# A change to a kernel

A Trainium2 kernel in raw Bass. Each change is traced through the code before it is run; then its result is given, and at the end why.

## The inputs

From the reference program:

~~~python
kernel_name = 'mk_xattn_ffn_d1_seqx_r4_e6dd6f'
~~~

The reference program's inputs, by name, type and shape:

~~~text
x: float32 [32, 128, 512]
ctx_2048: float32 [32, 128, 512]
mask_Bx1xSxS_fk0: float32 [32, 1, 128, 128]
L0_xattn_Wq: float32 [512, 512]
L0_xattn_Wk: float32 [512, 512]
L0_xattn_Wv: float32 [512, 512]
L0_xattn_Wo: float32 [512, 512]
L0_xattn_gate: float32 [1, 32, 1, 1]
L0_ffn_router_w: float32 [8, 512]
L0_ffn_w1: float32 [8, 704, 512]
L0_ffn_w2: float32 [8, 512, 352]
~~~

## The kernel

This version passes the check below. Parts that the changes do not touch are left out, as marked.

~~~python
from contextlib import ExitStack
import numpy as np
import concourse.bass as bass
from concourse import mybir
F32, F32R, F16 = mybir.dt.float32, mybir.dt.float32r, mybir.dt.float16
BF16, I32, U32 = mybir.dt.bfloat16, mybir.dt.int32, mybir.dt.uint32
ALU, ACT, AX = mybir.AluOpType, mybir.ActivationFunctionType, mybir.AxisListType
P = 128
NB = 32
T = NB * P
D = 512
NC_ = D // P
NH = 32
HD = D // NH
NE = 8
F = 352
FCH = [(0, 128), (128, 128), (256, 96)]
WS = 64.0
YS = 16.0
EPS = 1e-5
# ... lines 21 to 26 stand in the diff
TERMS = ((0, 0), (0, 1), (1, 0))
class Batch:
    def __init__(self, it, off, unroll=2):
        self.it, self.off, self.unroll = it, off, unroll
        self.n = unroll * it + off
        self.par = off % 2
    def shift(self, d):
        return Batch(self.it, self.off + d, self.unroll)
    def use(self, buffers):
        return self.unroll // buffers * self.it + self.off // buffers
class Event:
    def __init__(self, sem, per=1):
        self.sem, self.per = sem, per
    def at(self, batch, k=None):
        value = self.per * batch.n + (self.per if k is None else k)
        return max(value, 0) if isinstance(value, int) else value
# ... lines 43 to 47 left out
    def at(self, batch):
        value = 16 * batch.use(len(self.sems)) + 16
        return max(value, 0) if isinstance(value, int) else value
def attention_phase(nc, ctx, dram, keep):
    def sb(name, shape, dt):
        return ctx.enter_context(nc.sbuf_tensor(name, shape, dt))
    def ps(name, shape, dt):
        return ctx.enter_context(nc.psum_tensor(name, shape, dt))
    def ev(name, per=1):
        return Event(keep["semaphores"].enter_context(nc.semaphore(name)), per)
    def ld(name, n):
        return Loaded([keep["semaphores"].enter_context(nc.semaphore(f"{name}{k}")) for k in range(n)])
    w1s, count, ident16, held = keep["w1s"], keep["count"], keep["ident16"], keep["held"]
    entry, tab = keep["entry"], keep["tab"]
    wst = keep["wst"]
    iot, slot, tiles, ends, ex, begin, valid, at, exi, ati = keep["slots"]
    wts = keep["qkv"] + [sb("w_o", [P, NC_, 2, D], F16)]
    wq, wk, wv, wo = wts
    identr = sb("identr", [P, P], F32R)
# ... lines 67 to 73 stand in the diff
    xin = sb("xin", [P, 2, D], F32)
    xres = sb("xres", [P, 2, D], F32)
    cin = sb("cin", [P, D], F32)
    msk = sb("msk", [P, 2, P], F32)
    mskp = sb("mskp", [P, 2, 2, P], F32R)
    stat = sb("stat", [P, 2, 8], F32)
    mv = sb("mv", [P, 2, 4], F32)
    mhalf = sb("mhalf", [P, 1], F32)
    scale = sb("scale", [P, 1], F32)
    xcs = sb("xcs", [P, 2, D], F16)
    xT = sb("xT", [P, 2, NC_, P], F16)
    cT = sb("cT", [P, 2, NC_, P], F16)
    t1 = sb("t1", [P, D], F32)
    t2 = sb("t2", [P, D], F32)
    qs = sb("qs", [P, NH, 4, HD], F16)
    ks = sb("ks", [P, NH, 4, HD], F16)
    aks = sb("aks", [P, NH, 4, HD], F16)
    qz = sb("qz", [P, PAIRS, 2, P], F16)
    kk = sb("kk", [P, 2, PAIRS, P], F16)
    kst, akst = kk[:, 0], kk[:, 1]
    vv = sb("vv", [P, 2, 2, NH, VW], F32)
    mx = sb("mx", [P, 2, NH], F32)
    mr = sb("mr", [P, 2, NH], F32)
# ... lines 97 to 103 stand in the diff
    x2 = sb("x2", [P, D], F32)
    ohs = sb("ohs", [P, 2, D], F16)
    hT = sb("hT", [P, 2, NC_, P], F16)
    rwf = sb("rwf", [P, NC_, NE], F32)
    rw = sb("rw", [P, NC_, 2, NE], F16)
    lg = sb("lg", [P, NE], F32)
    top = sb("top", [P, 8], F32)
    key = sb("key", [P, 2, NE], F32)
    lowest = sb("lowest", [P, 2], F32)
    gap = sb("gap", [P, 4], F32)
    w2nd = sb("w2nd", [P, 1], F32)
    iota8 = sb("iota8", [P, NE], F32)
    ebase = sb("ebase", [P, NE], F32)
    oh = sb("oh", [P, 2, NE], F32)
    sel = sb("sel", [P, NE], BF16)
    unsel = sb("unsel", [P, NE], F32)
    wsel = sb("wsel", [P, NE], F32)
    tok = sb("tok", [P, 2], F32)
    pos = sb("pos", [P, NE], F32)
# ... lines 123 to 129 stand in the diff
    def half(bank):
        return bank[:, :].bitcast(F16).rearrange("p (a n) -> p a n", a=8)
    x_in, c_in, m_in, w_in = ld("x_in", 2), ld("c_in", 1), ld("m_in", 2), ld("w_in", 1)
    out_st, h2_st = ld("out_st", 1), ld("h2_st", 1)
    list_st, list_held = ev("list_st", 16 * NE), ev("list_held")
    const_in, wt_in = ld("const_in", 1), [ld(f"wt_in{k}", 1) for k in range(4)]
    pool_c, dve_c, act_c = ev("pool_c"), ev("dve_c"), ev("act_c")
    iot_d = ev("iot_d")
    wt_hi, wt_lo = ev("wt_hi"), ev("wt_lo")
    x_part = ev("x_part", 2)
    x_ve, x_rs, x_kept, x_n = (ev(n) for n in ("x_ve", "x_rs", "x_kept", "x_n"))
    x_hi, x_lo, x_tp, x_T = ev("x_hi"), ev("x_lo"), ev("x_tp"), ev("x_T")
    c_hi, c_lo, c_tp, c_T = ev("c_hi"), ev("c_lo"), ev("c_tp"), ev("c_T")
    ak_p, av_p, q_p, k_p, v_p = (ev(n) for n in ("ak_p", "av_p", "q_p", "k_p", "v_p"))
    ak_hi, ak_lo, av_v, v_v = ev("ak_hi"), ev("ak_lo"), ev("av_v"), ev("v_v")
    q_t1, q_t2, q_r, q_hi, q_lo = (ev(n) for n in ("q_t1", "q_t2", "q_r", "q_hi", "q_lo"))
    k_t1, k_t2, k_r, k_hi, k_lo = (ev(n) for n in ("k_t1", "k_t2", "k_r", "k_hi", "k_lo"))
    m_hi, m_lo = ev("m_hi"), ev("m_lo")
    w_sc, w_hi, w_lo = ev("w_sc"), ev("w_hi"), ev("w_lo")
    stk_t, stk_o = ev("stk_t", GROUPS), ev("stk_o", GROUPS)
# ... lines 150 to 155 stand in the diff
    h_ve, h_rs, h_n, h_hi, h_lo = (ev(n) for n in ("h_ve", "h_rs", "h_n", "h_hi", "h_lo"))
    h_tp, h_T, r_p, r_lg = (ev(n) for n in ("h_tp", "h_T", "r_p", "r_lg"))
    r_pick = ev("r_pick", 10)
    r_gap, r_ex, r_weigh = ev("r_gap"), ev("r_ex"), ev("r_weigh", 4)
    r_sel, r_un, r_row = (ev(n) for n in ("r_sel", "r_un", "r_row"))
    f_p, f_c, f_pos, f_cnt, f_step = ev("f_p"), ev("f_c"), ev("f_pos"), ev("f_cnt"), ev("f_step", 4)
    block = ctx.enter_context(nc.Block())
    A0 = Batch(0, 0)
    def walk(eng, step, first, last):
        def near(b, lacks):
            step(b, *(None if d in lacks else b.shift(d) for d in (-2, -1, 1, 2)))
# ... lines 167 to 177 left out
    def heads(t):
        return t[:, :].rearrange("p (h d) -> p h d", d=HD)
    def twice(t):
        return heads(t).unsqueeze(2).to_broadcast([P, NH, 2, HD])
    def slice_of(n, part):
        return w1s[:, bass.ds(n.n, 1), part, :].rearrange("p a n -> p (a n)")
    def m_bank():
        return md[0][:, :].bitcast(BF16)[:, 0:2 * P].rearrange(
            "p (a n) -> p a n", a=2)
    @block.sync
    def _(sp):
        def load_x(n):
# ... lines 190 to 192 left out
            sp.dma_start(xin[:, n.par, :], source).then_inc(x_in.sem(n), 16)
# ... lines 194 to 197 left out
        def load_m(n):
# ... lines 199 to 201 left out
            sp.dma_start(msk[:, n.par, :], source).then_inc(m_in.sem(n), 16)
# ... lines 203 to 213 left out
        for k, n in enumerate((0, 1, 2, 3)):
            stage = keep["stage"](n)
            sp.dma_start(stage, dram["w"][n]).then_inc(wt_in[n].sems[0], 16)
            if k == 0:
# ... lines 218 to 221 left out
                sp.dma_start(tg[:, :], dram["gate"].to_broadcast([P, NH])).then_inc(const_in.sems[0], 16)
# ... lines 223 to 246 left out
    def _(pool):
        marks = [0]
        def const(ins):
            ins.then_inc(pool_c.sem, 1)
            marks[0] += 1
            pool.wait_ge(pool_c.sem, marks[0])
        const(pool.memset(mhalf[:, :], -0.5))
        const(pool.memset(held[:, 2:4], 1.0))
        const(pool.memset(scale[:, :], WS))
        const(pool.memset(identf[:, :], 1.0))
        const(pool.affine_select(out=identf[:, :], in_=identf[:, :], compare_op=ALU.is_equal, fill=0.0,
                                 base=0, pattern=[[-1, P]], channel_multiplier=1))
# ... lines 259 to 265 stand in the diff
            const(pool.affine_select(out=hsel[:, :], in_=hsel[:, :], compare_op=ALU.not_equal, fill=1.0,
                                     base=-NH * part, pattern=[[-1, NH]], channel_multiplier=1))
        const(pool.iota(posi[:, 0:NE], pattern=[[1, NE]], base=0, channel_multiplier=0))
        const(pool.tensor_copy(iota8[:, :], posi[:, 0:NE]))
        const(pool.iota(posi[:, 0:1], pattern=[[1, 1]], base=0, channel_multiplier=1))
        const(pool.tensor_copy(tok[:, 0:1], posi[:, 0:1]))
        const(pool.tensor_scalar(tok[:, 1:2], tok[:, 0:1], -1.0, float(T - 1), ALU.mult, ALU.add))
        const(pool.tensor_scalar(ebase[:, :], iota8[:, :], float(T), None, ALU.mult))
        const(pool.memset(count[:, :], 0.0))
        def stage_a(n):
            pool.wait_ge(x_ve.sem, x_ve.at(n))
            pool.tensor_tensor(mv[:, 0, 3:4], mv[:, 0, 2:3], mhalf[:, :], ALU.pow).then_inc(x_rs.sem, 1)
        def x_low(n):
            pool.wait_ge(x_hi.sem, x_hi.at(n))
            pool.tensor_tensor(xcs[:, 1, :], nat[:, :], xcs[:, 0, :], ALU.subtract).then_inc(x_lo.sem, 1)
        def keep_x(n):
            pool.wait_ge(x_in.sem(n), x_in.at(n))
            pool.wait_ge(x_2.sem, x_2.at(n.shift(-2)))
            one = held[:, 2:3].to_broadcast([P, D])
            pool.tensor_tensor(xres[:, n.par, :], xin[:, n.par, :], one, ALU.mult).then_inc(x_kept.sem, 1)
        def rotate(n, e1, e2, er, eh, el, high, rest):
            pool.wait_ge(e1.sem, e1.at(n))
            pool.wait_ge(e2.sem, e2.at(n))
            pool.tensor_tensor(t1[:, :], t1[:, :], t2[:, :], ALU.add).then_inc(er.sem, 1)
# ... lines 290 to 304 left out
                stage_a(m)
                x_low(m)
            if c:
                enter_lists(c)
        def w_slice(n):
            pool.wait_ge(w_in.sem(n), w_in.at(n))
            by = scale[:, :].to_broadcast([P, 2 * F])
            pool.tensor_tensor(wst[:, :], wst[:, :], by, ALU.mult).then_inc(w_sc.sem, 1)
            pool.wait_ge(w_hi.sem, w_hi.at(n))
            pool.wait_ge(w_sc.sem, w_sc.at(n))
            pool.tensor_tensor(slice_of(n, 1), wst[:, :], slice_of(n, 0),
# ... lines 316 to 322 stand in the diff
            pool.tensor_tensor(mv[:, 1, 3:4], mv[:, 1, 2:3], mhalf[:, :], ALU.pow).then_inc(h_rs.sem, 1)
        def enter_lists(n):
            pool.wait_ge(f_pos.sem, f_pos.at(n))
            pool.wait_ge(r_row.sem, r_row.at(n))
            pool.wait_ge(list_held.sem, list_held.at(n.shift(-1)))
            pool.tensor_tensor(held[:, 1:2], held[:, 2:3], held[:, 2:3], ALU.add).then_inc(list_held.sem, 1)
            for e in range(NE):
                pool.indirect_dma_start(
                    out=dram["lists"], out_offset=bass.IndirectOffsetOnAxis(ap=posi[:, e:e + 1], axis=0),
                    in_=row[:, e, :], in_offset=None).then_inc(list_st.sem, 16)
        def first(n):
# ... lines 334 to 349 left out
    def _(act):
        def x_high(n):
            act.wait_ge(x_n.sem, x_n.at(n))
            act.wait_ge(c_tp.sem, c_tp.at(n.shift(-1)))
            act.activation(xcs[:, 0, :], nat[:, :], ACT.Copy).then_inc(x_hi.sem, 1)
        def ctx_hi(n):
            act.wait_ge(c_in.sem(n), c_in.at(n))
            act.wait_ge(x_tp.sem, x_tp.at(n))
            act.activation(xcs[:, 0, :], cin[:, :], ACT.Copy).then_inc(c_hi.sem, 1)
        act.wait_ge(const_in.sem(A0), const_in.at(A0.shift(2)))
        act.activation(tg[:, :], tg[:, :], ACT.Tanh).then_inc(act_c.sem, 1)
        for k, n in enumerate((0, 1, 2, 3)):
            act.wait_ge(wt_in[n].sem(A0), wt_in[n].at(A0))
            act.activation(wts[n][:, :, 0, :], keep["stage"](n), ACT.Copy, scale=WS).then_inc(wt_hi.sem, 1)
# ... lines 364 to 366 left out
        act.activation(rw[:, :, 0, :], rwf[:, :, :], ACT.Copy, scale=WS).then_inc(act_c.sem, 1)
        def x_turned(n):
            act.wait_ge(x_tp.sem, x_tp.at(n))
            act.wait_ge(v_p.sem, v_p.at(n.shift(-1)))
            act.activation(xT[:, :, :, :].rearrange("p a c n -> p (a c) n"), half(ma[0]),
                           ACT.Copy).then_inc(x_T.sem, 1)
        def ctx_turned(n):
            act.wait_ge(c_tp.sem, c_tp.at(n))
            act.wait_ge(av_p.sem, av_p.at(n.shift(-1)))
            act.activation(cT[:, :, :, :].rearrange("p a c n -> p (a c) n"), half(ma[0]),
                           ACT.Copy).then_inc(c_T.sem, 1)
        def ak_high(n):
            act.wait_ge(ak_p.sem, ak_p.at(n))
            act.wait_ge(stk_t.sem, stk_t.at(n.shift(-1)))
            act.activation(aks[:, :, 0:4:2, :], twice(ma[1]), ACT.Copy, scale=1 / WS).then_inc(ak_hi.sem, 1)
        def adapter_values(n):
            act.wait_ge(av_p.sem, av_p.at(n))
            act.wait_ge(av_pe.sem, av_pe.at(n.shift(-2)))
            act.activation(vv[:, n.par, 1, :, 0:HD], heads(ma[1]), ACT.Copy, scale=1 / WS).then_inc(av_v.sem, 1)
        def mask_hi(n):
            act.wait_ge(m_in.sem(n), m_in.at(n))
            act.wait_ge(t_pe.sem, t_pe.at(n.shift(-2)))
            act.activation(mskp[:, n.par, 0, :], msk[:, n.par, :], ACT.Copy).then_inc(m_hi.sem, 1)
        def q_high(n):
            act.wait_ge(q_r.sem, q_r.at(n))
            act.wait_ge(stk_t.sem, stk_t.at(n.shift(-1)))
            act.activation(qs[:, :, 0:2, :], twice(t1), ACT.Copy).then_inc(q_hi.sem, 1)
        def k_high(n):
            act.wait_ge(k_r.sem, k_r.at(n))
            act.wait_ge(stk_t.sem, stk_t.at(n.shift(-1)))
            act.activation(ks[:, :, 0:4:2, :], twice(t1), ACT.Copy).then_inc(k_hi.sem, 1)
        def own_values(n):
            act.wait_ge(v_p.sem, v_p.at(n))
            act.wait_ge(av_pe.sem, av_pe.at(n.shift(-2)))
            act.activation(vv[:, n.par, 0, :, 0:HD], heads(ma[0]), ACT.Copy, scale=1 / WS).then_inc(v_v.sem, 1)
        def stack_out(n, g):
            act.wait_ge(t_pe.sem, t_pe.at(n.shift(-1), 2 * g + 2))
            act.wait_ge(stk_t.sem, stk_t.at(n, g + 1))
            bank, pairs = half(ma[g % 2]), slice(2 * g, 2 * g + 2)
            for j in range(2):
                r = slice(64 * j, 64 * j + 64)
                act.activation(qz[r, pairs, j, :], bank[r, 0:2], ACT.Copy)
            keys = bank[:, 2:6].rearrange("p (k a) n -> p k a n", k=2)
            act.activation(kk[:, :, pairs, :], keys, ACT.Copy).then_inc(stk_o.sem, 1)
        def exps(n, u):
            path = u % 2
# ... lines 413 to 418 stand in the diff
        def out_hi(n):
            act.wait_ge(n_o.sem, n_o.at(n))
            act.wait_ge(h_tp.sem, h_tp.at(n.shift(-1)))
            act.wait_ge(h2_st.sem(n.shift(-1)), h2_st.at(n.shift(-1)))
            act.activation(ohs[:, 0, :], nat[:, :], ACT.Copy).then_inc(o_hi.sem, 1)
        def out_T(n):
            act.wait_ge(o_tp.sem, o_tp.at(n))
            act.wait_ge(o_p.sem, o_p.at(n.shift(-1)))
            act.activation(oT[:, :, :, :].rearrange("p a c n -> p (a c) n"), half(md[0]),
                           ACT.Copy).then_inc(o_T.sem, 1)
        def h_high(n):
            act.wait_ge(h_n.sem, h_n.at(n))
            act.wait_ge(o_tp.sem, o_tp.at(n))
            act.activation(ohs[:, 0, :], nat[:, :], ACT.Copy).then_inc(h_hi.sem, 1)
        def h_transposed(n):
            act.wait_ge(h_tp.sem, h_tp.at(n))
            act.wait_ge(r_p.sem, r_p.at(n.shift(-1)))
            act.activation(hT[:, :, :, :].rearrange("p a c n -> p (a c) n"), half(md[0]), ACT.Copy).then_inc(h_T.sem, 1)
        def router_exp(n):
            act.wait_ge(r_gap.sem, r_gap.at(n))
            act.activation(gap[:, 1:2], gap[:, 0:1], ACT.Exp, scale=1 / WS).then_inc(r_ex.sem, 1)
# ... lines 440 to 445 stand in the diff
                        mask_hi(n)
                    w_slice(b)
                if u == 1 and d:
                    out_hi(d)
                if u == 2 and n:
                    q_high(n)
                if u == 2 and c:
                    router_exp(c)
                if u == 3 and n:
                    ctx_turned(n)
                if u == 3 and d:
                    out_T(d)
                if u == 4 and n:
                    k_high(n)
                if u == 5 and d:
                    h_high(d)
                if u == 6 and n:
                    ak_high(n)
                if u == 7 and d:
                    h_transposed(d)
                if u == 11 and m:
# ... lines 467 to 472 stand in the diff
            if m:
                x_turned(m)
        def first(n):
            mask_hi(n)
            x_turned(n)
            ctx_hi(n)
            q_high(n)
            ctx_turned(n)
            k_high(n)
            ak_high(n)
            x_high(n.shift(1))
# ... lines 484 to 497 left out
    def _(dve):
# ... lines 499 to 501 left out
        def mask_lo(n):
            dve.wait_ge(m_hi.sem, m_hi.at(n))
            dve.tensor_tensor(mskp[:, n.par, 1, :], msk[:, n.par, :], mskp[:, n.par, 0, :].bitcast(F32),
                              ALU.subtract).then_inc(m_lo.sem, 1)
        def x_low(n):
            dve.wait_ge(x_hi.sem, x_hi.at(n))
            dve.tensor_tensor(xcs[:, 1, :], nat[:, :], xcs[:, 0, :], ALU.subtract).then_inc(x_lo.sem, 1)
        def stats_x(n):
            dve.wait_ge(x_in.sem(n), x_in.at(n))
            dve.bn_stats(stat[:, 0, 0:6], xin[:, n.par, :]).then_inc(x_part.sem, 1)
            dve.wait_ge(x_part.sem, x_part.at(n, 1))
            dve.memset(held[:, 0:1], 0.0)
            dve.bn_aggr(mv[:, 0, 0:2], stat[:, 0, 0:6]).then_inc(x_part.sem, 1)
            dve.wait_ge(x_part.sem, x_part.at(n, 2))
            dve.tensor_scalar(mv[:, 0, 2:3], mv[:, 0, 1:2], EPS, None, ALU.add).then_inc(x_ve.sem, 1)
        def norm_x(n):
            dve.wait_ge(x_rs.sem, x_rs.at(n))
            dve.wait_ge(h_hi.sem, h_hi.at(n.shift(-3)))
            dve.wait_ge(h_lo.sem, h_lo.at(n.shift(-3)))
            dve.tensor_scalar(nat[:, :], xin[:, n.par, :], mv[:, 0, 0:1], mv[:, 0, 3:4], ALU.subtract,
# ... lines 522 to 527 stand in the diff
        for k, n in enumerate((0, 1, 2, 3)):
            if k == 0:
                stats_x(A0)
                norm_x(A0)
            if k == 1:
                x_low(A0)
                mask_lo(A0)
            dve.wait_ge(wt_hi.sem, k + 1)
            dve.scalar_tensor_tensor(out=wts[n][:, :, 1, :], in0=keep["stage"](n), scalar=WS,
                                     in1=wts[n][:, :, 0, :], op0=ALU.mult, op1=ALU.subtract).then_inc(wt_lo.sem, 1)
        dve.wait_ge(act_c.sem, 2)
        dve.scalar_tensor_tensor(out=rw[:, :, 1, :], in0=rwf[:, :, :], scalar=WS, in1=rw[:, :, 0, :],
                                 op0=ALU.mult, op1=ALU.subtract).then_inc(dve_c.sem, 1)
        dve.wait_ge(const_in.sem(A0), const_in.at(A0.shift(2)))
        def ak_low(n):
            dve.wait_ge(ak_hi.sem, ak_hi.at(n))
            for j in range(2):
                i = dve.scalar_tensor_tensor(out=aks[:, :, 2 * j + 1, :], in0=heads(ma[1]), scalar=1 / WS,
                                             in1=aks[:, :, 0, :], op0=ALU.mult, op1=ALU.subtract)
            i.then_inc(ak_lo.sem, 1)
        def rotate(n, tab, bank, proj, e1, e2, free):
            dve.wait_ge(proj.sem, proj.at(n))
            free()
            cos = rope[:, tab, :].unsqueeze(1).to_broadcast([P, NH, HD])
            dve.tensor_tensor(heads(t1), heads(bank), cos, ALU.mult).then_inc(e1.sem, 1)
            for j in range(2):
                a, z = slice(8 * j, 8 * j + 8), slice(8 - 8 * j, 16 - 8 * j)
                sin = rope[:, tab + 1, a].unsqueeze(1).to_broadcast([P, NH, HD // 2])
                i = dve.tensor_tensor(heads(t2)[:, :, a], heads(bank)[:, :, z], sin, ALU.mult)
# ... lines 557 to 562 left out
        def rotate_k(n):
            def free():
                dve.wait_ge(q_lo.sem, q_lo.at(n))
                dve.wait_ge(q_hi.sem, q_hi.at(n))
            rotate(n, 2, ma[1], k_p, k_t1, k_t2, free)
        def maxima(n, g):
            dve.wait_ge(s_pe.sem, s_pe.at(n, g + 1))
            dve.wait_ge(s_own.sem, s_own.at(n, g))
            dve.tensor_reduce(mx[:, 1, 4 * g:4 * g + 4], sm[1][:, :, :], AX.X, ALU.max).then_inc(s_ad.sem, 1)
            for j in range(4):
                h = 4 * g + j
                i = dve.tensor_tensor_reduce(sm[0][:, j, :], sm[0][:, j, :], msk[:, n.par, :], 1.0, -3.4028235e38,
                                             ALU.add, ALU.max, mx[:, 0, h:h + 1])
            i.then_inc(s_own.sem, 1)
        def neg_max(n):
            dve.wait_ge(s_own.sem, s_own.at(n))
            dve.wait_ge(s_ad.sem, s_ad.at(n))
            dve.wait_ge(mp_t.sem, mp_t.at(n.shift(-1)))
            p3 = [mp[:, :, k, :] for k in range(3)]
            dve.tensor_scalar(p3[0], mx[:, :, :], -1.0, None, ALU.mult).then_inc(m_part.sem, 1)
            dve.wait_ge(m_part.sem, m_part.at(n, 1))
            dve.scalar_tensor_tensor(out=mr[:, :, :], in0=mx[:, :, :], scalar=-1.0, in1=p3[0],
                                     op0=ALU.mult, op1=ALU.subtract).then_inc(m_part.sem, 1)
            dve.wait_ge(m_part.sem, m_part.at(n, 2))
            dve.tensor_copy(p3[1], mr[:, :, :]).then_inc(m_part.sem, 1)
            dve.wait_ge(m_part.sem, m_part.at(n, 3))
            dve.tensor_tensor(mr[:, :, :], mr[:, :, :], p3[1], ALU.subtract).then_inc(m_part.sem, 1)
            dve.wait_ge(m_part.sem, m_part.at(n, 4))
            dve.tensor_copy(p3[2], mr[:, :, :]).then_inc(mp3.sem, 1)
# ... lines 592 to 608 stand in the diff
                dve.wait_ge(x_hi.sem, x_hi.at(x_batch))
                dve.wait_ge(x_lo.sem, x_lo.at(x_batch))
            dve.wait_ge(n_o1.sem, n_o1.at(n))
# ... lines 612 to 618 stand in the diff
        def residual(n):
            dve.wait_ge(o_p.sem, o_p.at(n))
            dve.wait_ge(x_kept.sem, x_kept.at(n))
            dve.wait_ge(out_st.sem(n.shift(-1)), out_st.at(n.shift(-1)))
            dve.scalar_tensor_tensor(out=x2[:, :], in0=md[1][:, :], scalar=1 / WS, in1=xres[:, n.par, :],
                                     op0=ALU.mult, op1=ALU.add).then_inc(x_2.sem, 1)
            dve.wait_ge(x_2.sem, x_2.at(n))
            dve.bn_stats(stat[:, 1, 0:6], x2[:, :]).then_inc(h_part.sem, 1)
            dve.wait_ge(h_part.sem, h_part.at(n, 1))
            dve.memset(held[:, 0:1], 0.0)
            dve.bn_aggr(mv[:, 1, 0:2], stat[:, 1, 0:6]).then_inc(h_part.sem, 1)
            dve.wait_ge(h_part.sem, h_part.at(n, 2))
            dve.tensor_scalar(mv[:, 1, 2:3], mv[:, 1, 1:2], EPS, None, ALU.add).then_inc(h_ve.sem, 1)
        def norm_h(n):
# ... lines 633 to 635 left out
            dve.tensor_scalar(nat[:, :], x2[:, :], mv[:, 1, 0:1], mv[:, 1, 3:4], ALU.subtract,
                              ALU.mult).then_inc(h_n.sem, 1)
        def h_low(n):
            dve.wait_ge(h_hi.sem, h_hi.at(n))
            dve.tensor_tensor(ohs[:, 1, :], nat[:, :], ohs[:, 0, :], ALU.subtract).then_inc(h_lo.sem, 1)
        def router_logits(n):
            dve.wait_ge(r_p.sem, r_p.at(n))
            dve.tensor_copy(lg[:, :], md[1][:, 0:NE]).then_inc(r_lg.sem, 1)
        def router_top(n):
# ... lines 645 to 649 left out
            for k in range(2):
# ... lines 651 to 653 left out
                dve.tensor_tensor(key[:, k, :], key[:, k, :], iota8[:, :], ALU.add).then_inc(r_pick.sem, 1)
                dve.wait_ge(r_pick.sem, r_pick.at(n, 3 + 4 * k))
                if k:
                    dve.scalar_tensor_tensor(out=key[:, k, :], in0=oh[:, 0, :], scalar=2.0 * NE,
                                             in1=key[:, k, :], op0=ALU.mult, op1=ALU.add).then_inc(r_pick.sem, 1)
# ... lines 659 to 661 left out
                dve.tensor_scalar(oh[:, k, :], iota8[:, :], -float(NE), lowest[:, k:k + 1], ALU.add,
                                  ALU.is_equal).then_inc(r_pick.sem, 1)
                dve.wait_ge(r_pick.sem, r_pick.at(n, 5 + 5 * k))
            dve.wait_ge(f_p.sem, f_p.at(n.shift(-1)))
            dve.tensor_tensor(sel[:, :], oh[:, 0, :], oh[:, 1, :], ALU.add).then_inc(r_sel.sem, 1)
        def router_counts(n):
            dve.wait_ge(f_p.sem, f_p.at(n))
            dve.tensor_tensor(pos[:, :], md[1][:, 0:NE], count[:, :], ALU.add).then_inc(f_c.sem, 1)
            dve.wait_ge(f_c.sem, f_c.at(n))
            dve.tensor_tensor(count[:, :], md[1][:, NE:2 * NE], count[:, :], ALU.add).then_inc(f_cnt.sem, 1)
        def router_weights(n):
            dve.wait_ge(r_ex.sem, r_ex.at(n))
            dve.tensor_scalar(gap[:, 2:3], gap[:, 1:2], 1.0, None, ALU.add).then_inc(r_weigh.sem, 1)
            dve.wait_ge(r_weigh.sem, r_weigh.at(n, 1))
            dve.reciprocal(gap[:, 3:4], gap[:, 2:3]).then_inc(r_weigh.sem, 1)
# ... lines 677 to 682 left out
            dve.tensor_copy(row[:, :, :].bitcast(I32)[:, :, 0], tok[:, 0:1].to_broadcast([P, NE]))
            dve.scalar_tensor_tensor(out=row[:, :, 1], in0=oh[:, 1, :], scalar=w2nd[:, :], in1=wsel[:, :],
                                     op0=ALU.mult, op1=ALU.add).then_inc(r_row.sem, 1)
            dve.tensor_scalar(unsel[:, :], sel[:, :], -1.0, 1.0, ALU.mult, ALU.add).then_inc(r_un.sem, 1)
            dve.wait_ge(r_un.sem, r_un.at(n))
            dve.scalar_tensor_tensor(out=pos[:, :], in0=unsel[:, :], scalar=tok[:, 1:2], in1=pos[:, :],
                                     op0=ALU.mult, op1=ALU.add).then_inc(f_step.sem, 1)
            dve.wait_ge(f_step.sem, f_step.at(n, 1))
            dve.tensor_tensor(pos[:, :], pos[:, :], ebase[:, :], ALU.add).then_inc(f_step.sem, 1)
            dve.wait_ge(f_step.sem, f_step.at(n, 2))
            dve.tensor_copy(posi[:, :], pos[:, :]).then_inc(f_pos.sem, 1)
            dve.tensor_tensor(key[:, :, :], oh[:, :, :], pos[:, :].unsqueeze(1).to_broadcast([P, 2, NE]),
                              ALU.mult).then_inc(f_step.sem, 1)
            dve.wait_ge(f_step.sem, f_step.at(n, 3))
            dve.tensor_reduce(entry[:, bass.ds(n.n, 1), :].rearrange("p a k -> p (a k)"), key[:, :, :], AX.X,
                              ALU.add)
            dve.tensor_scalar(tok[:, 0:1], tok[:, 0:1], float(P), None, ALU.add)
            dve.tensor_scalar(tok[:, 1:2], tok[:, 1:2], float(-P), None, ALU.add).then_inc(f_step.sem, 1)
            dve.wait_ge(f_step.sem, f_step.at(n, 4))
        def step(b, c, d, n, m):
# ... lines 703 to 712 left out
            if c:
                router_top(c)
                router_counts(c)
            if n:
                rotate_k(n)
            if c:
                router_weights(c)
            values_out(b, 0)
            if d:
                residual(d)
                norm_h(d)
                h_low(d)
            if n:
                ak_low(n)
            values_out(b, 1)
            if d:
                router_logits(d)
            if m:
                stats_x(m)
            if n:
                maxima(n, 0)
            if m:
                norm_x(m)
            if n:
                maxima(n, 1)
                maxima(n, 2)
            values_out(b, 2)
            if n:
                for g in range(3, 7):
                    maxima(n, g)
            values_out(b, 3)
            if n:
                maxima(n, 7)
                neg_max(n)
        def first(n):
            rotate_q(n)
            ctx_lo(n)
            rotate_k(n)
            ak_low(n)
            stats_x(n.shift(1))
            norm_x(n.shift(1))
            for g in range(GROUPS):
                maxima(n, g)
            neg_max(n)
        def last(n):
            norm_out(n)
            sum_out(n, None)
            router_top(n.shift(-1))
# ... lines 761 to 771 left out
        def experts_slots():
# ... lines 773 to 784 left out
            table(dve.tensor_copy(steps[:, 1:NE, :], steps[:, 0:1, :].to_broadcast([P, NE - 1, T // P])))
            table(dve.tensor_tensor(steps[:, :, :], count[:, :].unsqueeze(2).to_broadcast([P, NE, T // P]),
                                    steps[:, :, :], ALU.is_gt))
            table(dve.tensor_reduce(tiles[:, :], steps[:, :, :], AX.X, ALU.add))
            table(dve.tensor_tensor_scan(ends[:, :], tiles[:, :], tiles[:, :], 0.0, ALU.add, ALU.bypass))
            table(dve.tensor_tensor(past[:, :, :], ends[:, :].unsqueeze(1).to_broadcast([P, SLOTS, NE]),
                                    slot[:, :].unsqueeze(2).to_broadcast([P, SLOTS, NE]), ALU.is_le))
            table(dve.tensor_tensor(past2[:, :, :], past[:, :, :],
                                    tiles[:, :].unsqueeze(1).to_broadcast([P, SLOTS, NE]), ALU.mult))
            table(dve.tensor_reduce(ex[:, :], past[:, :, :], AX.X, ALU.add))
            table(dve.tensor_reduce(begin[:, :], past2[:, :, :], AX.X, ALU.add))
# ... lines 796 to 798 left out
            table(dve.scalar_tensor_tensor(out=at[:, :], in0=ex[:, :], scalar=float(T // P), in1=at[:, :],
                                           op0=ALU.mult, op1=ALU.add))
# ... lines 801 to 805 left out
    def _(pe):
# ... lines 807 to 861 left out
        def scores(n, g):
# ... lines 863 to 865 left out
            for path, keys, used in ((1, akst, s_ad), (0, kst, s_own)):
                pe.wait_ge(used.sem, used.at(n, g))
                for j in range(4):
                    h = 4 * g + j
                    i = pe.matmul(sm[path][:, j, :], qz[:, h // 2, h % 2, :], keys[:, h // 2, :],
                                  start=True, stop=True)
            i.then_inc(s_pe.sem, 1)
        def max_turn(n):
            pe.wait_ge(mp3.sem, mp3.at(n))
            for path in range(2):
                i = pe.transpose(m_bank()[0:3 * NH, path, :], mp[:, path, :, :].rearrange("p a h -> p (a h)"),
                                 ident_bf[:, :])
            i.then_inc(mp_t.sem, 1)
        def scores_T(n, u):
            g, path = u // 2, u % 2
# ... lines 881 to 886 left out
            bank, keys = st[path], (kst, akst)[path]
# ... lines 888 to 891 left out
            if path == 0:
                for part in range(2):
                    pe.matmul(bank[:, :, :], mskp[:, n.par, part, :],
                              identr[:, :].unsqueeze(1).to_broadcast([P, 4, P]), start=False, stop=False,
                              skip_group_check=True)
            for j in range(4):
                h = 4 * g + j
                i = pe.matmul(bank[:, j, :], hsel[:, h:h + 1].to_broadcast([3 * NH, P]), mT[:, path, :],
                              start=False, stop=(j == 3), skip_group_check=True)
            i.then_inc(t_pe.sem, 1)
        def values(n, u):
            g, path = u // 2, u % 2
            pe.wait_ge(p_ex.sem, p_ex.at(n, u + 1))
            if u == 0:
# ... lines 906 to 917 stand in the diff
            transposes(md[0], ohs).then_inc(o_tp.sem, 1)
        def out_project(n):
            pe.wait_ge(o_T.sem, o_T.at(n))
            pe.wait_ge(f_cnt.sem, f_cnt.at(n.shift(-1)))
            pe.wait_ge(f_c.sem, f_c.at(n.shift(-1)))
            project(md[1], oT, wo).then_inc(o_p.sem, 1)
        def h_turn(n):
            pe.wait_ge(h_lo.sem, h_lo.at(n))
            pe.wait_ge(h_hi.sem, h_hi.at(n))
            transposes(md[0], ohs).then_inc(h_tp.sem, 1)
        def router(n):
            pe.wait_ge(h_T.sem, h_T.at(n))
            project(md[1], hT, rw, NE).then_inc(r_p.sem, 1)
# ... lines 931 to 937 stand in the diff
                if u == 1 and n:
                    q(n)
                if u == 2 and n:
                    k(n)
                    ctx_turn(n)
                if u == 2 and d:
                    out_turn(d)
                if u == 3 and c:
                    places(c)
                if u == 4 and d:
                    out_project(d)
                if u == 5 and n:
                    ak(n)
                if u == 7 and d:
                    h_turn(d)
                if u == 8 and d:
                    router(d)
                if u >= 8 and n:
                    stack(n, u - 8)
                if u >= 9 and n:
# ... lines 958 to 968 stand in the diff
                max_turn(n)
        def first(n):
            pe.wait_ge(dve_c.sem, 1)
            x_turn(n)
            wait_weight(1)
            q(n)
            wait_weight(2)
            k(n)
            ctx_turn(n)
            ak(n)
            stack(n, 0)
# ... lines 980 to 997 left out
def expert_phase(nc, ctx, dram, keep):
    def sb(name, shape, dt):
        return ctx.enter_context(nc.sbuf_tensor(name, shape, dt))
    def ps(name, shape, dt):
        return ctx.enter_context(nc.psum_tensor(name, shape, dt))
    def sem(name):
        return keep["semaphores"].enter_context(nc.semaphore(name))
    def ev(name, per=1):
        return Event(sem(name), per)
    w1s, count, ident16, held = keep["w1s"], keep["count"], keep["ident16"], keep["held"]
    entry, tab = keep["entry"], keep["tab"]
    iot, slot, tiles, ends, ex, begin, valid, at, exi, ati = keep["slots"]
# ... lines 1010 to 1029 left out
    y1 = [[ps(f"y1_{k}{j}", [P, 512], F32) for j in range(2)] for k in range(2)]
    px = ps("px", [P, 8, P], F16)
    py = ps("py", [P, 8, P], F16)
    y2 = [ps(f"y2_{k}", [P, 512], F32) for k in range(2)]
    w2_in = keep["w2_in"]
    w2_hi, w2_lo = ev("w2_hi"), ev("w2_lo")
# ... lines 1036 to 1038 left out
    gather_held = ev("gather_held")
    kept_in = ev("kept_in", 16)
    x2_in, o_st = (Loaded([sem(f"{n}{k}") for k in range(LB)]) for n in ("x2_in", "o_st"))
    res_in = [Event(sem(f"res_in{k}"), 32) for k in range(LB)]
    i_cp, res_held, sum_1, sum_2 = ev("i_cp"), ev("res_held"), ev("sum_1"), ev("sum_2")
    w_row, g_tp, g_T, gate_p, up_p, g_silu, y_a, y_hi, y_lo, y_tp, y_T, y_p, y_o = (
        ev(n) for n in ("w_row", "g_tp", "g_T", "gate_p", "up_p", "g_silu", "y_a", "y_hi", "y_lo", "y_tp",
# ... lines 1046 to 1120 left out
    def _(pool):
        def step(s, is_first, is_last):
# ... lines 1123 to 1125 left out
            pool.tensor_tensor(held[:, 0:1], held[:, 2:3], held[:, 2:3], ALU.add).then_inc(gather_held.sem, 1)
            pool.indirect_dma_start(
                out=hg[:, s.par, :, :].rearrange("p a n -> p (a n)"), out_offset=None, in_=dram["h2_rows"],
# ... lines 1129 to 1133 left out
        def results(n):
# ... lines 1135 to 1137 left out
            pool.tensor_tensor(held[:, 1:2], held[:, 2:3], held[:, 2:3], ALU.add).then_inc(res_held.sem, 1)
# ... lines 1139 to 1145 left out
    def _(act):
        def rows_turned(s):
            act.wait_ge(g_tp.sem, g_tp.at(s))
            act.wait_ge(up_p.sem, up_p.at(s.shift(-2)))
            act.activation(hgT[:, s.par, :, :, :].rearrange("p a c n -> p (a c) n"), px[:, :, :],
                           ACT.Copy).then_inc(g_T.sem, 1)
        for e in range(NE):
            act.wait_ge(w2_in[e % LB], 32 * (e // LB) + 32)
            act.activation(w2s[:, e, 0:2, 0, :], w2f[e % LB][:, 0:2, :], ACT.Copy, scale=WS).then_inc(w2_hi.sem, 1)
            act.activation(w2s[0:96, e, 2, 0, :], w2f[e % LB][0:96, 2, :], ACT.Copy, scale=WS).then_inc(w2_hi.sem, 1)
            if e == LB - 1:
                rows_turned(Batch(0, 0, LB))
        def step(s, is_first, is_last):
            act.wait_ge(gate_p.sem, gate_p.at(s))
            act.wait_ge(y_a.sem, y_a.at(s.shift(-1)))
            act.activation(sg[:, :], y1[s.par][0][:, 0:F], ACT.Silu, scale=1 / WS).then_inc(g_silu.sem, 1)
# ... lines 1162 to 1165 left out
            act.activation(yp[:, 0, :], ya[:, :], ACT.Copy).then_inc(y_hi.sem, 1)
# ... lines 1167 to 1170 left out
        def expert_out(s):
# ... lines 1172 to 1174 left out
            act.activation(yo[s.off % LB][:, :], y2[s.par][:, :], ACT.Copy, scale=wrow[:, s.par:s.par + 1]
# ... lines 1176 to 1178 left out
    def _(dve):
# ... lines 1180 to 1190 left out
        def result_rows():
            table(dve.tensor_scalar(last_of[:, :], slot[:, 1:NE], float(T), None, ALU.mult))
            table(dve.tensor_scalar(shift[:, :], tiles[:, 0:NE - 1], float(P), -float(T), ALU.mult, ALU.add))
            entries = entry[:, :, :].rearrange("p b k -> p (b k)")
            table(dve.tensor_tensor(beyond[:, :, :], entries.unsqueeze(2).to_broadcast([P, 2 * NB, NE - 1]),
                                    last_of[:, :].unsqueeze(1).to_broadcast([P, 2 * NB, NE - 1]), ALU.is_ge))
            table(dve.tensor_tensor(beyond[:, :, :], beyond[:, :, :],
                                    shift[:, :].unsqueeze(1).to_broadcast([P, 2 * NB, NE - 1]), ALU.mult))
            table(dve.tensor_reduce(moved[:, :], beyond[:, :, :], AX.X, ALU.add))
            table(dve.tensor_tensor(moved[:, :], moved[:, :], entries, ALU.add))
            table(dve.tensor_copy(res_row[:, :], moved[:, :]))
        def step(s, is_first, is_last):
            dve.wait_ge(l_in.sem(s), l_in.at(s))
            dve.wait_ge(y_o.sem, y_o.at(s.shift(-2)))
            dve.scalar_tensor_tensor(out=wrow[:, s.par:s.par + 1], in0=lrow[:, s.off % LB, 1:2],
# ... lines 1206 to 1211 left out
            dve.scalar_tensor_tensor(out=ya[:, :], in0=y1[s.par][1][:, 0:F], scalar=YS / WS, in1=sg[:, :],
# ... lines 1213 to 1228 left out
        def add(n):
# ... lines 1230 to 1238 left out
            dve.tensor_tensor(yo[n.off % LB][:, :], rows, res[n.off % LB][:, 0, :],
                              ALU.add).then_inc(sum_1.sem, 1)
            dve.wait_ge(sum_1.sem, sum_1.at(n))
            dve.tensor_tensor(yo[n.off % LB][:, :], yo[n.off % LB][:, :], res[n.off % LB][:, 1, :],
                              ALU.add).then_inc(sum_2.sem, 1)
        walk_tokens(dve, numbers, add)
    @block.tensor
    def _(pe):
        def turn_rows(s):
            pe.wait_ge(g_in.sem(s), g_in.at(s))
            pe.wait_ge(g_T.sem, g_T.at(s.shift(-1)))
            for part in range(2):
                for c in range(NC_):
                    i = pe.transpose(px[:, part * NC_ + c, :], hg[:, s.par, part, c * P:(c + 1) * P], ident16[:, :])
            i.then_inc(g_tp.sem, 1)
        def inner(s, j, e):
# ... lines 1255 to 1257 left out
            for a, z in TERMS:
                for c in range(NC_):
                    w = w1s[:, bass.ds(e * NC_ + c, 1), z, j * F:(j + 1) * F].rearrange("p a n -> p (a n)")
                    i = pe.matmul(y1[s.par][j][:, 0:F], hgT[:, s.par, a, c, :], w, start=(n == 0), stop=(n == 11))
# ... lines 1262 to 1270 left out
        def outer(s, e):
# ... lines 1272 to 1274 left out
            for a, z in TERMS:
                for k, (f0, fn) in enumerate(FCH):
                    w = w2s[0:fn, bass.ds(e, 1), k, z, :].rearrange("p a n -> p (a n)")
                    i = pe.matmul(y2[s.par][:, :], yT[0:fn, a, k, :], w, start=(n == 0), stop=(n == 8))
# ... lines 1279 to 1341 left out
def rope_tables():
    inv = 1.0 / 10000.0 ** (np.arange(0, HD, 2, dtype=np.float32) / HD)
# ... lines 1344 to 1346 left out
    q, k = np.float32(HD ** -0.5 / WS), np.float32(1 / WS)
    return np.stack([cos * q, sin * q, cos * k, sin * k], 1)
def kernel(x, ctx_2048, mask_Bx1xSxS_fk0, L0_xattn_Wq, L0_xattn_Wk, L0_xattn_Wv, L0_xattn_Wo, L0_xattn_gate,
# ... lines 1350 to 1356 left out
    arrays = {
        "x": np.asarray(x), "ctx": np.asarray(ctx_2048), "mask": np.asarray(mask_Bx1xSxS_fk0).reshape(NB, P, P),
        "wq": chunks(L0_xattn_Wq), "wk": chunks(L0_xattn_Wk), "wv": chunks(L0_xattn_Wv), "wo": chunks(L0_xattn_Wo),
        "gate": np.asarray(L0_xattn_gate).reshape(1, NH), "router": chunks(np.asarray(L0_ffn_router_w).T),
# ... lines 1361 to 1371 left out
~~~

## The check

Each version is built for the chip and then run in the instruction-level simulator with its race detector on. The run must end, and the outputs must be finite and agree with the reference within bounds. A version can fail by a data race, a semaphore race, a deadlock, NaN or inf, wrong values, a read of memory that it has not written, or a refusal by the build. The simulator fills memory that was never written with NaN and refuses most reads of bytes that still belong to an earlier tile. The race detector takes semaphore waits and drains, with what follows from them, as order. Queue order serves between TensorE's matmuls and transposes, except in the row-tile case below; on another engine it does not order a compute instruction's write after an earlier compute instruction's read, whatever the distance. It also counts as data races, when nothing orders them, two engines on one PSUM bank and 32-partition quadrant, reads included; two matmuls from different row tiles of one tiling mode into one bank and quadrant; and two Pool instructions in which different Q7 cores both read or both write the same 16 partitions, the cores being counted from each operand's start partition. A wait on an engine's compute instruction covers its earlier compute instructions. Most reads of SBUF or PSUM bytes last written under another tensor's name are refused, padding included.

## Change 1, to the kernel above

~~~diff
--- before.py
+++ after.py
@@ -21,6 +21,7 @@
 PAIRS = NH // 2
 GROUPS = NH // 4
 VW = HD + 1
+VC = 32
 LB = 4
 SLOTS = 2 * T // P + NE - 1
 TAB = 16
@@ -67,7 +68,7 @@
     identf = sb("identf", [P, P], F32)
     ident_bf = sb("ident_bf", [P, P], BF16)
     tri = sb("tri", [P, P], BF16)
-    ones = sb("ones", [P, P], BF16)
+    ones = sb("ones", [P, 2], BF16)
     hsel = sb("hsel", [3 * NH, NH], BF16)
     rope = sb("rope", [P, 4, HD], F32)
     tg = sb("tg", [P, NH], F32)
@@ -97,7 +98,8 @@
     mp = sb("mp", [P, 2, 3, NH], BF16)
     mT = sb("mT", [3 * NH, 2, P], BF16)
     pr = sb("pr", [P, 2, 4, P], F32)
-    avs = sb("avs", [P, NH, 2, VW], F32)
+    avs = sb("avs", [P, 2, NH, VW], F32)
+    avT = sb("avT", [P, 4, P], F32)
     rc = sb("rc", [P, NH, 2], F32)
     nat = sb("nat", [P, D], F32)
     oT = sb("oT", [P, 2, NC_, P], F16)
@@ -123,7 +125,8 @@
     posi = sb("posi", [P, NE], I32)
     row = sb("row", [P, NE, 2], F32)
     st = [ps(f"st{k}", [P, 4, P], F32) for k in range(2)]
-    av = [ps(f"av{k}", [P, 8, 2, VW], F32) for k in range(2)]
+    vT = ps("vT", [P, 4, P], F32)
+    av = ps("av", [P, 4, P], F32)
     ma = [ps(f"ma{k}", [P, 512], F32) for k in range(2)]
     md = [ps(f"md{k}", [P, 512], F32) for k in range(2)]
     sm = [bank[:, :].rearrange("p (a n) -> p a n", a=4) for bank in md]
@@ -150,6 +153,7 @@
     s_pe, s_ad, s_own = ev("s_pe", GROUPS), ev("s_ad", GROUPS), ev("s_own", GROUPS)
     m_part, mp3, mp_t, m_T = ev("m_part", 4), ev("mp3"), ev("mp_t"), ev("m_T")
     t_pe, p_ex, av_pe, av_s = ev("t_pe", 2 * GROUPS), ev("p_ex", 2 * GROUPS), ev("av_pe", 2 * GROUPS), ev("av_s", 4)
+    v_T, v_back = ev("v_T", 4), ev("v_back", 4)
     n_rc, n_rg, n_o1, n_o2, n_o = (ev(n) for n in ("n_rc", "n_rg", "n_o1", "n_o2", "n_o"))
     o_hi, o_lo, o_tp, o_T, o_p, x_2 = (ev(n) for n in ("o_hi", "o_lo", "o_tp", "o_T", "o_p", "x_2"))
     h_part = ev("h_part", 2)
@@ -259,7 +263,7 @@
         const(pool.memset(vv[:, :, :, :, HD:VW], 1.0))
         const(pool.memset(qz[:, :, :, :], 0.0))
         const(pool.memset(ones[:, :], 1.0))
-        const(pool.affine_select(out=tri[:, :], in_=ones[:, :], compare_op=ALU.is_gt, fill=0.0,
+        const(pool.affine_select(out=tri[:, :], in_=ones[:, 0:1].to_broadcast([P, P]), compare_op=ALU.is_gt, fill=0.0,
                                  base=0, pattern=[[1, P]], channel_multiplier=-1))
         const(pool.memset(hsel[:, :], 0.0))
         for part in range(3):
@@ -316,7 +320,7 @@
                                ALU.subtract).then_inc(w_lo.sem, 1)
         def own_out(n):
             pool.wait_ge(n_rc.sem, n_rc.at(n))
-            pool.tensor_tensor(avs[:, :, 0, 0:HD], avs[:, :, 0, 0:HD],
+            pool.tensor_tensor(avs[:, 0, :, 0:HD], avs[:, 0, :, 0:HD],
                                rc[:, :, 0:1].to_broadcast([P, NH, HD]), ALU.mult).then_inc(n_o1.sem, 1)
         def norm_h(n):
             pool.wait_ge(h_ve.sem, h_ve.at(n))
@@ -413,6 +417,10 @@
             act.wait_ge(t_pe.sem, t_pe.at(n, u + 1))
             act.wait_ge(av_pe.sem, av_pe.at(n, u - 1))
             act.activation(pr[:, path, :, :], st[path][:, :, :], ACT.Exp).then_inc(p_ex.sem, 1)
+        def values_T(n, o):
+            act.wait_ge(av_pe.sem, av_pe.at(n, 4 * o + 4))
+            act.wait_ge(v_back.sem, v_back.at(n, o))
+            act.activation(avT[:, :, :], vT[:, :, :], ACT.Copy).then_inc(v_T.sem, 1)
         def w_slice(n):
             act.wait_ge(w_sc.sem, w_sc.at(n))
             act.activation(slice_of(n, 0), wst[:, :], ACT.Copy).then_inc(w_hi.sem, 1)
@@ -440,6 +448,8 @@
         def step(b, c, d, n, m):
             for u in range(2 * GROUPS):
                 exps(b, u)
+                if u >= 5 and u % 4 == 1:
+                    values_T(b, u // 4 - 1)
                 if u == 0:
                     if n:
                         ctx_hi(n)
@@ -467,6 +477,7 @@
                     x_high(m)
                 if u >= 8 and n:
                     stack_out(n, u - 8)
+            values_T(b, 3)
             if n:
                 own_values(n)
                 adapter_values(n)
@@ -522,6 +533,7 @@
                               ALU.mult).then_inc(x_n.sem, 1)
         pool_c_all = 20
         dve.wait_ge(pool_c.sem, pool_c_all)
+        dve.memset(vT[:, :, :], 0.0)
         dve.tensor_copy(ident16[:, :], identf[:, :]).then_inc(dve_c.sem, 1)
         dve.tensor_copy(identr[:, :], identf[:, :]).then_inc(dve_c.sem, 1)
         dve.tensor_copy(ident_bf[:, :], identf[:, :]).then_inc(dve_c.sem, 1)
@@ -592,17 +604,18 @@
             dve.wait_ge(mp_t.sem, mp_t.at(n))
             dve.tensor_copy(mT[:, :, :], m_bank()[0:3 * NH]).then_inc(m_T.sem, 1)
         def values_out(n, o):
-            dve.wait_ge(av_pe.sem, av_pe.at(n, 4 * o + 4))
+            dve.wait_ge(v_back.sem, v_back.at(n, o + 1))
             if o == 0:
                 dve.wait_ge(n_o.sem, n_o.at(n.shift(-1)))
-            dve.tensor_copy(avs[:, 8 * o:8 * o + 8, :, :], av[o % 2][:, :, :, :]).then_inc(av_s.sem, 1)
+            dve.tensor_copy(avs[:, :, 8 * o:8 * o + 8, :], av[:, :, :].rearrange(
+                "p (a g) (j c) -> p a (g j) c", a=2, c=VC)[:, :, :, 0:VW]).then_inc(av_s.sem, 1)
         def norm_out(n):
             dve.wait_ge(av_s.sem, av_s.at(n))
-            dve.reciprocal(rc[:, :, :], avs[:, :, :, HD]).then_inc(n_rc.sem, 1)
+            dve.reciprocal(rc[:, :, :], avs[:, :, :, HD].rearrange("p a h -> p h a")).then_inc(n_rc.sem, 1)
             dve.wait_ge(n_rc.sem, n_rc.at(n))
             dve.tensor_tensor(rc[:, :, 1], rc[:, :, 1], tg[:, :], ALU.mult).then_inc(n_rg.sem, 1)
             dve.wait_ge(n_rg.sem, n_rg.at(n))
-            dve.tensor_tensor(avs[:, :, 1, 0:HD], avs[:, :, 1, 0:HD],
+            dve.tensor_tensor(avs[:, 1, :, 0:HD], avs[:, 1, :, 0:HD],
                               rc[:, :, 1:2].to_broadcast([P, NH, HD]), ALU.mult).then_inc(n_o2.sem, 1)
         def sum_out(n, x_batch):
             if x_batch:
@@ -612,7 +625,7 @@
             dve.wait_ge(n_o2.sem, n_o2.at(n))
             dve.wait_ge(h_hi.sem, h_hi.at(n.shift(-1)))
             dve.wait_ge(h_lo.sem, h_lo.at(n.shift(-1)))
-            dve.tensor_tensor(heads(nat), avs[:, :, 0, 0:HD], avs[:, :, 1, 0:HD], ALU.add).then_inc(n_o.sem, 1)
+            dve.tensor_tensor(heads(nat), avs[:, 0, :, 0:HD], avs[:, 1, :, 0:HD], ALU.add).then_inc(n_o.sem, 1)
         def out_low(n):
             dve.wait_ge(o_hi.sem, o_hi.at(n))
             dve.tensor_tensor(ohs[:, 1, :], nat[:, :], ohs[:, 0, :], ALU.subtract).then_inc(o_lo.sem, 1)
@@ -906,12 +919,18 @@
                 pe.wait_ge(av_v.sem, av_v.at(n))
                 pe.wait_ge(v_v.sem, v_v.at(n))
             if u % 4 == 0:
-                pe.wait_ge(av_s.sem, av_s.at(n, u // 4 - 1))
+                pe.wait_ge(v_T.sem, v_T.at(n, u // 4))
             for j in range(4):
                 h = 4 * g + j
-                i = pe.matmul(av[g // 2 % 2][:, h % 8, path, :], pr[:, path, j, :], vv[:, n.par, path, h, :],
-                              start=True, stop=True)
+                i = pe.matmul(vT[VC * j:VC * j + VW, 2 * path + g % 2, :], vv[:, n.par, path, h, :],
+                              pr[:, path, j, :], start=True, stop=True)
             i.then_inc(av_pe.sem, 1)
+        def values_back(n, o):
+            pe.wait_ge(v_T.sem, v_T.at(n, o + 1))
+            pe.wait_ge(av_s.sem, av_s.at(n, o))
+            for k in range(4):
+                i = pe.transpose(av[:, k, :], avT[:, k, :], identf[:, :])
+            i.then_inc(v_back.sem, 1)
         def out_turn(n):
             pe.wait_ge(o_hi.sem, o_hi.at(n))
             pe.wait_ge(o_lo.sem, o_lo.at(n))
@@ -931,7 +950,7 @@
         def places(n):
             pe.wait_ge(r_sel.sem, r_sel.at(n))
             pe.matmul(md[1][:, 0:NE], tri[:, :], sel[:, :], start=True, stop=True)
-            pe.matmul(md[1][:, NE:2 * NE], ones[:, :], sel[:, :], start=True, stop=True).then_inc(f_p.sem, 1)
+            pe.matmul(md[1][:, NE:2 * NE], ones[:, 0:1].to_broadcast([P, P]), sel[:, :], start=True, stop=True).then_inc(f_p.sem, 1)
         def step(b, c, d, n, m):
             for u in range(2 * GROUPS):
                 scores_T(b, u)
@@ -958,11 +977,14 @@
                     scores(n, u - 9)
                 if u:
                     values(b, u - 1)
+                if u >= 6 and u % 4 == 2:
+                    values_back(b, u // 4 - 1)
             values(b, 2 * GROUPS - 1)
             if n:
                 scores(n, GROUPS - 1)
                 v(n)
                 avp(n)
+            values_back(b, 3)
             if m:
                 x_turn(m)
             if n:
~~~

### Trace

1. Hunks in order.
 - `VC = 32` is a new constant.
 - `ones` shrinks from [P, P] to [P, 2] BF16.
 - `avs` becomes [P, 2, NH, VW], and `avT` [P, 4, P] F32 is new.
 - PSUM `av` x2 is replaced by `vT` and `av`, each [P, 4, P] F32.
 - Events `v_T` and `v_back` are new, per 4.
 - Pool: `tri` reads a broadcast `ones` column, and `own_out` uses new `avs` indices.
 - ACT: `values_T` copies vT to avT, called at u = 5, 9, 13 and after the loop.
 - DVE: memset of `vT`. `values_out` waits on `v_back` and reads `av`. `norm_out` and `sum_out` are re-indexed.
 - PE: `values` writes `vT` with swapped operands, and `values_back` is new, called at u = 6, 10, 14 and after the loop. `places` reads a broadcast `ones`.

2. PSUM space. `vT` and `av` take 4*128*4 = 2048 bytes, one bank each. `st` 2, `vT` 1, `av` 1, `ma` 2 and `md` 2 make 8 banks, the same as before. In SBUF `avT` adds 2048 bytes per partition and `ones` gives back about 250; the total cannot be formed from the printed lines.

3. New matmul in `values`. The stationary operand is `vv[:, n.par, path, h, :]` [128, 17], the moving operand `pr[:, path, j, :]` [128, 128], and the output 17 partitions from 0, 32, 64 or 96. The Trainium skill's PSUM page clears written bits per bank and 32-partition quadrant. Each j has its own quadrant, and each matmul is complete in itself, so `start=True` loses no partial sum. Both operands are F32.

4. Who writes partitions 17..31 of each quadrant of `vT` before ACT reads the whole tile? `dve.memset(vT[:, :, :], 0.0)` does, in the DVE queue before the first `dve_c` increment, and PE's `pe.wait_ge(dve_c.sem, 1)` in `first` covers it. A matmul leaves those rows' data alone, so zeros stay. The question closes. The constant 20 also stands, because the number of `const` calls is unchanged.

5. Layout. The transpose gives av[q, 2*path + g%2, 32j + c]. The rearrangement with a=2, c=32 gives [P, 2, 8, 32], cut to 17 columns. For o = 1, g = 3, j = 2 the inner index is 4 + 2 = 6, so `avs` index 8 + 6 = 14 = 4*3 + 2 = h. Denominator column HD = 16 is read as [P, NH, 2] into `rc`. The indices agree. `identf` is F32 like `avT` and `av`, written by Pool before `pool_c` reaches 20.

6. `ones`: column 0 is written by the memset of the whole small tile. A zero-step stationary operand is also how `hsel` is fed. The sum over tokens is unchanged.

7. Buffer reuse. Does PE overwrite `vT` under ACT? `values` at u = 4 waits `v_T.at(n, 1)`, and ACT's `values_T(n, 0)` waits `av_pe.at(n, 4)`, so the bank passes in turn. `avT` is guarded by `v_back.at(n, o)`, and `av` by `av_s.at(n, o)` against DVE's read. No race or bank conflict appears here.

8. Liveness, first octet. PE at u = 5 runs scores_T(b, 5), then values(b, 4), which needs `v_T` = 4b + 1. ACT at u = 5 runs `exps(b, 5)` (needs t_pe for u = 5, already issued) and then `values_T(b, 0)`. PE at u = 6 then runs values(b, 5) and values_back(b, 0), making `v_back` 4b + 1. ACT's `h_high(d)` comes after `values_T` in its queue; it needs DVE `norm_h(d)`, which follows `values_out(b, 0)`, and that wait is now met. The first octet passes.

9. Second octet. DVE's order in `step` is `values_out(b, 0)`, residual, norm_h, h_low, ak_low, `values_out(b, 1)`, `router_logits(d)`, `stats_x(m)`, `maxima(n, 0)`, `norm_x(m)`, `maxima(n, 1)`. The changed line is `dve.wait_ge(v_back.sem, v_back.at(n, o + 1))`, so `values_out(b, 1)` needs `v_back` >= 4b + 2.

10. Where does PE make the value 4b + 2? `if u >= 6 and u % 4 == 2:` gives values_back(b, 10//4 - 1 = 1) at u = 10, at the end of that trip. Earlier in the same trip comes `if u >= 9 and n: scores(n, u - 9)`, that is scores(n, 1).

11. What does scores(n, 1) wait for? `for path, keys, used in ((1, akst, s_ad), (0, kst, s_own))` with `pe.wait_ge(used.sem, used.at(n, g))`. With g = 1 and per = GROUPS = 8 that is `s_ad` >= 8n + 1. The printed increment of `s_ad` is in `maxima`, once per g, so 8n + 1 comes from maxima(n, 0).

12. Numbers for b = 0, n = 1. DVE's `first` ran eight maxima of batch 0, so `s_ad` is 8. PE at u = 9 runs scores(1, 0), which needs 8 and passes. PE at u = 10 needs `s_ad` >= 9. DVE reaches maxima(1, 0) only after values_out(0, 1), which needs `v_back` >= 2. After u = 6 `v_back` is 1, and the next increment sits behind scores(1, 1) in PE's queue. PE waits for DVE and DVE waits for PE.

13. Could another order break this? Both waits stand in in-order queues. `near` passes n = b + 1, so the body with n runs for the first pair. The removed wait was `av_pe.at(n, 8)`, met by values(b, 7) at PE u = 8, before scores(n, 1). The new wait moved the release two trips later, past the point where PE begins to need `maxima`.

14. Third octet, briefly. values_out(b, 2) comes after maxima(n, 2) and needs values_back(b, 2) at u = 14, which is behind scores(n, 5) at u = 14. That needs maxima(n, 4), behind values_out(b, 2) on DVE. The same cycle recurs, if the second octet were ever passed.

15. Weighing. Layout, initial writes and buffer hand-offs hold. The cycle of step 12 is fixed by the order of the two queues, so it is met in the first full step on any schedule: PE stands at scores(1, 1) and DVE at values_out(0, 1). A build refusal over SBUF space stays a small, unformed possibility. The forecast is a hang.

Verdict before the run: it deadlocks (chance of passing: 3 in 100).

### Result

The version deadlocked.

~~~text
DeadlockException: Deadlock detected!
simulate(): machine quiescent with 46 timeline(s) still parked — deadlock:
  core 0 I-2355: parked on SemWait { wait: SyncWait { sync_type: semaphore, id: 177, ant_name: Some("v_back"), wait_mode: sem_ge_imm, wait_value: Some(2), wait_reg: None }, receive_overhead_ns: 7 }
  core 0 I-350: parked on SemWait { wait: SyncWait { sync_type: semaphore, id: 127, ant_name: Some("x_ve"), wait_mode: sem_ge_imm, wait_value: Some(3), wait_reg: None }, receive_overhead_ns: 35 }
  core 0 I-4529: parked on SemWait { wait: SyncWait { sync_type: semaphore, id: 166, ant_name: Some("s_ad"), wait_mode: sem_ge_imm, wait_value: Some(9), wait_reg: None }, receive_overhead_ns: 29 }
[cut]
~~~

## Trying a fix

Steps 12 and 14 found it. I-2355, parked on `v_back` for 2, is DVE's `values_out(0, 1)`; I-4529, parked on `s_ad` for 9, is PE's `scores(1, 1)`. I-350, on `x_ve` for 3, waits behind DVE. The remaining lines are cut.

~~~diff
--- before.py
+++ after.py
@@ -955,4 +955,6 @@
             for u in range(2 * GROUPS):
                 scores_T(b, u)
+                if u >= 5 and u % 4 == 1:
+                    values_back(b, u // 4 - 1)
                 if u == 1 and n:
                     q(n)
@@ -978,6 +980,4 @@
                 if u:
                     values(b, u - 1)
-                if u >= 6 and u % 4 == 2:
-                    values_back(b, u // 4 - 1)
             values(b, 2 * GROUPS - 1)
             if n:
~~~

At u = 5, 9 and 13 the return now needs only `values_T`, whose `exps(b, u)` needs the preceding `scores_T`. It precedes `scores(n, 0)` and `scores(n, 4)`, so `values_out(b, 1)` and `values_out(b, 2)` are released before their later maxima are required. The last return needs `scores(n, 7)`, fed by `maxima(n, 6)`, already ahead of `values_out(b, 3)`. Counts and space stay the same. A left-out wait or a numerical fault hidden by the hang remains the risk. Chance of passing: 86 in 100.

The patched version passed the check.

The pass confirms that both middle cycles are gone; the patched version was not run on a chip. It cures the fault with the layout and waits kept. The forecast's "needs only `values_T`" is false: `values_back` also waits for `av_s.at(n, o)`, met by the earlier `values_out`. The order on PE changes with it: `ak(n)`, `stack(n, u - 8)` and `scores(n, u - 9)` of those trips now queue behind the return. The failing run got past the first return at u = 6.

## Why change 1 failed

The rule comes from the code: each queue meets its waits in program order, so the increment that a wait needs must not stand behind another wait that can be met only by an instruction queued after the first one. Before the change `values_out` waited for `av_pe`. `values(b, 7)` supplied it at u = 8 and `values(b, 11)` at u = 12, before PE needed the maxima behind them.

A chip would very likely hang too (not run): the Trainium skill's page on hangs lists an unsatisfiable set of semaphore waits as a usual cause.

The trace in hindsight. The forecast was right, by the real cause. Steps 9 to 12 decided it, and they hold. Step 14's cycle is real, though PE would stop one trip sooner than the place it names: `scores(n, 4)` at u = 13 needs `s_ad` 8n + 4, from `maxima(n, 3)` behind `values_out(b, 2)`. With DVE's order kept, the third return therefore has to precede `scores(n, 4)`, as it does in the patched version. Step 8's release of the first octet leaned on left-out PE helpers such as `ak`; the message supports it, since DVE stood at the second value of `v_back`. The SBUF doubt of step 15 is settled: the build finished and the simulator ran.

To carry over. When a consumer's wait is moved to an event produced later in another engine's unrolled loop, list what that engine waits for before the new increment, and check that none of it comes, directly or through another engine, from an instruction behind the consumer's wait in the consumer's own queue. Here that has to be checked for each octet.
